# A change to a kernel

A Trainium2 kernel in raw Bass. Each change is traced through the code before it is run; then its result is given, and at the end why.

## The kernel

This version passes the check below.

~~~python
import concourse.bass as bass
from concourse import mybir
from contextlib import ExitStack
P = 128
SEQ = 256
HALF = 4
TILES = 2 * HALF
HW = HALF * P
GW = TILES * P
EPS = 1e-5
def sandwich(nc, x, A_param, B_vec, C_vec, D_vec, W_proj, b_proj, gamma, beta, W_r, W_k, W_v, mu_r, mu_k, out):
    fp32 = mybir.dt.float32
    ALU = mybir.AluOpType
    ACT = mybir.ActivationFunctionType
    AX = mybir.AxisListType.X
    tokens = x.shape[0] * x.shape[1]
    GROUPS = tokens // GW
    LAST = GROUPS - 1
    x_dram = x.rearrange("b l c -> (b l) c").rearrange("(n p) c -> p n c", p=P)
    out_dram = out.rearrange("b l c -> (b l) c").rearrange("(n p) c -> p n c", p=P)
    def column(v):
        return v.rearrange("(p a) -> p a", a=1)
    ctx = ExitStack()
    with ctx:
        def sb(name, *shape):
            return ctx.enter_context(nc.sbuf_tensor(name, [P, *shape], fp32))
        def pb(name):
            return ctx.enter_context(nc.psum_tensor(name, [P, HW], fp32))
        def sem(name):
            return ctx.enter_context(nc.semaphore(name))
        ident = sb("ident", P)
        prefix_ones = sb("prefix_ones", SEQ)
        neg_half = sb("neg_half", TILES)
        eps_tile = sb("eps_tile", TILES)
        a_col = sb("a_col", 1)
        b_col = sb("b_col", 1)
        c_col = sb("c_col", 1)
        d_col = sb("d_col", 1)
        bias_col = sb("bias_col", 1)
        bias_row = sb("bias_row", P)
        gamma_row = sb("gamma_row", P)
        beta_row = sb("beta_row", P)
        mu_rows = sb("mu_rows", 2, P)
        w_rk = sb("w_rk", 2, P)
        w_pv = sb("w_pv", 2, P)
        a_pow = sb("a_pow", 1, 8)
        pow_up = sb("pow_up", SEQ)
        pow_down = sb("pow_down", SEQ)
        pow_token = sb("pow_token", 2, P)
        mixed = sb("mixed", 4, P)
        mixed_T = sb("mixed_T", 4, P)
        pv_T = sb("pv_T", 2, P)
        sums = sb("sums", 8)
        x_all = sb("x_all", GROUPS * GW)
        xn = [sb(f"xn{h}", HW) for h in range(2)]
        xn_pow = [sb(f"xn_pow{h}", HW) for h in range(2)]
        xnT = [sb(f"xnT{h}", HW) for h in range(2)]
        conv_scaled = [sb(f"conv_scaled{h}", HW) for h in range(2)]
        conv = [sb(f"conv{h}", HW) for h in range(2)]
        gelu = [sb(f"gelu{h}", HW) for h in range(2)]
        y = [sb(f"y{h}", HW) for h in range(2)]
        ts_ = [sb(f"t_scaled{h}", HW) for h in range(2)]
        tsT = [sb(f"tsT{h}", 2, SEQ + 1) for h in range(2)]
        k_act = [sb(f"k_act{h}", HW) for h in range(2)]
        tanh = [sb(f"tanh{h}", HW) for h in range(2)]
        f = [sb(f"f{h}", HW) for h in range(2)]
        junk = sb("junk", GW)
        def stats(name):
            return {"raw": sb(f"{name}_raw", TILES, 6),
                    **{k: sb(f"{name}_{k}", TILES) for k in ("diff", "m2", "sq", "msum", "negmean", "ve", "r")}}
        Sx, Sy, St, Sf = (stats(n) for n in ("sx", "sy", "st", "sf"))
        z_var = sb("z_var", TILES)
        z_ve = sb("z_ve", TILES)
        z_r = sb("z_r", TILES)
        x_bias = sb("x_bias", TILES)
        y_shift = sb("y_shift", TILES)
        t_shift = sb("t_shift", TILES)
        f_shift = sb("f_shift", TILES)
        out_bias = sb("out_bias", TILES)
        ps_xT, ps_prefix, ps_z0, ps_z1, ps_tT, ps_k, ps_r, ps_v = (
            pb(n) for n in ("ps_xT", "ps_prefix", "ps_z0", "ps_z1", "ps_tT", "ps_k", "ps_r", "ps_v"))
        ps_z = [ps_z0, ps_z1]
        s_vecs, s_rows, s_wts = sem("vecs_loaded"), sem("rows_loaded"), sem("weights_loaded")
        s_const, s_A, s_pow, s_chain = sem("constants"), sem("A_ready"), sem("powers_ready"), sem("setup_chain")
        s_mixed, s_setupT, s_ready = sem("mixed_ready"), sem("setup_transposed"), sem("weights_ready")
        s_bias, s_filled = sem("bias_ready"), sem("filled")
        s_x0, s_x1, s_xrest = sem("x0_loaded"), sem("x1_loaded"), sem("x_rest_loaded")
        x_stats, x_moments, x_scale = sem("x_stats"), sem("x_moments"), sem("x_scale")
        xn_ready, xn_pow_ready, xT_ready, xT_copied = (sem(n) for n in (
            "xn_ready", "xn_pow_ready", "xT_ready", "xT_copied"))
        prefix_ready, scaled_ready, conv_ready, gelu_ready = (sem(n) for n in (
            "prefix_ready", "scaled_ready", "conv_ready", "gelu_ready"))
        z_ready, y_scaled, y_ready = sem("z_ready"), sem("y_scaled"), sem("y_ready")
        z_squares, z_scale = sem("z_squares"), sem("z_scale")
        y_stats, y_moments, y_scale, t_ready = (sem(n) for n in ("y_stats", "y_moments", "y_scale", "t_ready"))
        t_stats, t_moments, t_scale = sem("t_stats"), sem("t_moments"), sem("t_scale")
        ts_ready, tT_ready, tT_copied = sem("ts_ready"), sem("tT_ready"), sem("tT_copied")
        k_ready, r_ready, relu_done, k_act_ready, tanh_done, v_ready, f_ready = (sem(n) for n in (
            "k_ready", "r_ready", "relu_done", "k_act_ready", "tanh_done", "v_ready", "f_ready"))
        f_stats, f_moments, f_scale = sem("f_stats"), sem("f_moments"), sem("f_scale")
        out_partial, out_ready, stored = sem("out_partial"), sem("out_ready"), sem("stored")
        pc = {n: sem(f"pool_{n}") for n in ("x", "z", "y", "t", "f", "f_shift")}
        dc = {n: (sem(f"dve_{n}_diff"), sem(f"dve_{n}_sq")) for n in ("x", "y", "t", "f")}
        block = ctx.enter_context(nc.Block())
        def tile(t, j):
            return t[:, j * P:(j + 1) * P]
        def xa(g, j, n=1):
            return x_all[:, bass.ds(g * GW + j * P, n * P)]
        def later(eng, s, value, g):
            if not isinstance(g, int) or value > 0:
                eng.wait_ge(s, value)
        @block.sync
        def _(sp):
            sp.dma_start(x_all[:, 0:GW].rearrange("p (n c) -> p n c", c=P), x_dram[:, 0:TILES, :]).then_inc(s_x0, 16)
            sp.dma_start(x_all[:, GW:2 * GW].rearrange("p (n c) -> p n c", c=P),
                         x_dram[:, TILES:2 * TILES, :]).then_inc(s_x1, 16)
            with sp.Fori(2, GROUPS) as g:
                sp.dma_start(x_all[:, bass.ds(g * GW, GW)].rearrange("p (n c) -> p n c", c=P),
                             x_dram[:, bass.ds(g * TILES, TILES), :]).then_inc(s_xrest, 16)
            with sp.Fori(0, GROUPS) as g:
                sp.wait_ge(out_ready, g + 1)
                sp.dma_start(out_dram[:, bass.ds(g * TILES, TILES), :],
                             x_all[:, bass.ds(g * GW, GW)].rearrange("p (n c) -> p n c", c=P)).then_inc(stored, 16)
            sp.wait_ge(stored, 16 * GROUPS)
        @block.gpsimd
        def _(pool):
            g_ = nc.gpsimd
            g_.memset(ident[:], 0.0).then_inc(s_filled, 1)
            g_.memset(prefix_ones[:], 1.0).then_inc(s_filled, 1)
            g_.memset(neg_half[:], -0.5)
            g_.memset(eps_tile[:], EPS)
            for h in range(2):
                g_.memset(tsT[h][:, :, 0:1], 0.0)
            pool.wait_ge(s_filled, 2)
            g_.affine_select(out=ident[:], in_=ident[:], compare_op=ALU.not_equal, fill=1.0, base=0,
                             pattern=[[-1, P]], channel_multiplier=1)
            g_.affine_select(out=prefix_ones[:], in_=prefix_ones[:], compare_op=ALU.is_ge, fill=0.0, base=0,
                             pattern=[[1, SEQ]], channel_multiplier=-1).then_inc(s_const, 1)
            def inverse_std(s, done, g):
                g_.tensor_tensor(s["r"][:], s["ve"][:], neg_half[:], ALU.pow).then_inc(done, 1)
                g_.tensor_scalar(s["negmean"][:], s["msum"][:], -0.5, None, ALU.mult).then_inc(done, 1)
                pool.wait_ge(done, 2 * g + 2)
            def pre_scale(g):
                pool.wait_ge(x_moments, g + 1)
                later(pool, xn_ready, 2 * g, g)
                inverse_std(Sx, pc["x"], g)
                g_.tensor_tensor(x_bias[:], Sx["negmean"][:], Sx["r"][:], ALU.mult).then_inc(x_scale, 1)
            def xn_times_pow(g, h):
                n = 2 * g + h
                pool.wait_ge(xn_ready, n + 1)
                later(pool, prefix_ready, n - 1, g)
                g_.tensor_tensor(xn_pow[h][:].rearrange("p (q l) -> p q l", l=SEQ),
                                 xn[h][:].rearrange("p (q l) -> p q l", l=SEQ),
                                 pow_token[:].rearrange("p j c -> p (j c)")[:, None, :].to_broadcast([P, 2, SEQ]),
                                 ALU.mult).then_inc(xn_pow_ready, 1)
            def z_scale_of(g):
                pool.wait_ge(z_squares, g + 1)
                later(pool, y_scaled, 2 * g, g)
                g_.tensor_tensor(z_ve[:], z_var[:], eps_tile[:], ALU.add).then_inc(pc["z"], 1)
                pool.wait_ge(pc["z"], g + 1)
                g_.tensor_tensor(z_r[:], z_ve[:], neg_half[:], ALU.pow).then_inc(z_scale, 1)
            def add_beta(g, h):
                pool.wait_ge(y_scaled, 2 * g + h + 1)
                yv = y[h][:].rearrange("p (j c) -> p j c", c=P)
                g_.tensor_tensor(yv, yv, beta_row[:, None, :].to_broadcast([P, HALF, P]), ALU.add).then_inc(y_ready, 1)
            def y_scale_of(g):
                pool.wait_ge(y_moments, g + 1)
                later(pool, t_ready, g, g)
                inverse_std(Sy, pc["y"], g)
                g_.tensor_tensor(y_shift[:], Sy["negmean"][:], Sy["r"][:], ALU.mult).then_inc(y_scale, 1)
            def t_scale_of(g):
                pool.wait_ge(t_moments, g + 1)
                later(pool, ts_ready, 2 * g, g)
                g_.tensor_tensor(St["r"][:], St["ve"][:], neg_half[:], ALU.pow).then_inc(t_scale, 1)
                g_.tensor_copy(t_shift[:], y_shift[:]).then_inc(pc["t"], 1)
            def f_scale_of(g):
                pool.wait_ge(f_moments, g + 1)
                inverse_std(Sf, pc["f"], g)
                g_.tensor_tensor(f_shift[:], Sf["negmean"][:], Sf["r"][:], ALU.mult).then_inc(pc["f_shift"], 1)
                later(pool, out_ready, g, g)
                pool.wait_ge(pc["t"], g + 1)
                pool.wait_ge(pc["f_shift"], g + 1)
                g_.tensor_tensor(out_bias[:], f_shift[:], t_shift[:], ALU.add).then_inc(f_scale, 1)
            def body(g, pre=True, mid=True, back=True):
                if back:
                    t_scale_of(g - 1)
                if mid:
                    z_scale_of(g)
                if pre:
                    pre_scale(g + 1)
                if mid:
                    add_beta(g, 0)
                    add_beta(g, 1)
                if pre:
                    xn_times_pow(g + 1, 0)
                if mid:
                    y_scale_of(g)
                if pre:
                    xn_times_pow(g + 1, 1)
                if back:
                    f_scale_of(g - 1)
            pool.wait_ge(s_const, 1)
            pre_scale(0)
            pool.wait_ge(s_pow, 1)
            xn_times_pow(0, 0)
            xn_times_pow(0, 1)
            pool.wait_ge(s_rows, 16 * 5)
            body(0, back=False)
            body(1)
            with pool.Fori(2, LAST) as g:
                body(g)
            body(LAST, pre=False)
            body(GROUPS, pre=False, mid=False)
        @block.scalar
        def _(act):
            a_ = nc.scalar
            for dst, src in ((a_col, A_param), (b_col, B_vec), (c_col, C_vec), (d_col, D_vec), (bias_col, b_proj)):
                act.dma_start(dst[:], column(src)).then_inc(s_vecs, 16)
            for i, w in enumerate((W_proj, W_v)):
                act.dma_start(w_pv[:, i, :], w).then_inc(s_wts, 16)
            for i, w in enumerate((W_r, W_k)):
                act.dma_start(w_rk[:, i, :], w).then_inc(s_wts, 16)
            for dst, src in ((mu_rows[:, 0, :], mu_r), (mu_rows[:, 1, :], mu_k), (bias_row[:], b_proj),
                             (gamma_row[:], gamma), (beta_row[:], beta)):
                act.dma_start(dst, src.partition_broadcast(P)).then_inc(s_rows, 16)
            act.wait_ge(s_vecs, 16 * 5)
            a_.activation(a_pow[:, 0, 0:1], a_col[:], ACT.Sigmoid).then_inc(s_A, 1)
            def normalise(g, h):
                n = 2 * g + h
                act.wait_ge(x_scale, g + 1)
                later(act, xT_ready, n - 1, g)
                later(act, xn_pow_ready, n - 1, g)
                for j in range(HALF):
                    k = h * HALF + j
                    last = a_.activation(tile(xn[h], j), xa(g, k), ACT.Identity, bias=x_bias[:, k:k + 1],
                                         scale=Sx["r"][:, k:k + 1])
                last.then_inc(xn_ready, 1)
            def copy_xT(g, h):
                n = 2 * g + h
                act.wait_ge(xT_ready, n + 1)
                later(act, z_ready, n - 1, g)
                a_.activation(xnT[h][:], ps_xT[:], ACT.Identity, bias=bias_col[:]).then_inc(xT_copied, 1)
            def gelu_of(g, h):
                n = 2 * g + h
                act.wait_ge(conv_ready, n + 1)
                later(act, z_ready, n - 1, g)
                a_.activation(gelu[h][:], conv[h][:], ACT.Gelu).then_inc(gelu_ready, 1)
            def square_z(g):
                later(act, z_scale, g, g)
                for h in range(2):
                    act.wait_ge(z_ready, 2 * g + h + 1)
                    for j in range(HALF):
                        k = h * HALF + j
                        last = a_.activation(tile(junk, k), tile(ps_z[h], j), ACT.Square, scale=float(P) ** -0.5,
                                             accum_out=z_var[:, k:k + 1])
                last.then_inc(z_squares, 1)
            def finish(g):
                act.wait_ge(out_partial, g + 1)
                for k in range(TILES):
                    last = a_.activation(xa(g, k), xa(g, k), ACT.Identity, bias=out_bias[:, k:k + 1])
                last.then_inc(out_ready, 1)
            def copy_tT(g, h):
                n = 2 * g + h
                act.wait_ge(tT_ready, n + 1)
                later(act, r_ready, n - 1, g)
                a_.activation(tsT[h][:, :, 1:SEQ + 1], ps_tT[:].rearrange("p (q l) -> p q l", l=SEQ),
                              ACT.Copy).then_inc(tT_copied, 1)
            def relu_k(g, h):
                n = 2 * g + h
                act.wait_ge(k_ready, n + 1)
                later(act, v_ready, n - 1, g)
                a_.activation(k_act[h][:], ps_k[:], ACT.Relu).then_inc(relu_done, 1)
            def square_k(g, h):
                act.wait_ge(relu_done, 2 * g + h + 1)
                a_.activation(k_act[h][:], k_act[h][:], ACT.Square).then_inc(k_act_ready, 1)
            def tanh_r(g, h):
                n = 2 * g + h
                act.wait_ge(r_ready, n + 1)
                later(act, f_ready, n - 1, g)
                a_.activation(tanh[h][:], ps_r[:], ACT.Tanh, scale=0.5).then_inc(tanh_done, 1)
            def body(g, pre=True, mid=True, back=True, post=True):
                if mid:
                    copy_xT(g, 0)
                    gelu_of(g, 0)
                    copy_xT(g, 1)
                    gelu_of(g, 1)
                if post:
                    finish(g - 2)
                if mid:
                    square_z(g)
                if back:
                    copy_tT(g - 1, 0)
                    copy_tT(g - 1, 1)
                if pre:
                    normalise(g + 1, 0)
                if back:
                    relu_k(g - 1, 0)
                    tanh_r(g - 1, 0)
                    square_k(g - 1, 0)
                if pre:
                    normalise(g + 1, 1)
                if back:
                    relu_k(g - 1, 1)
                    tanh_r(g - 1, 1)
                    square_k(g - 1, 1)
            normalise(0, 0)
            normalise(0, 1)
            act.wait_ge(s_bias, 1)
            body(0, back=False, post=False)
            body(1, post=False)
            with act.Fori(2, LAST) as g:
                body(g)
            body(LAST, pre=False)
            body(GROUPS, pre=False, mid=False)
            finish(LAST)
        @block.vector
        def _(dve):
            v_ = nc.vector
            link_count = [0]
            def link(ins):
                link_count[0] += 1
                ins.then_inc(s_chain, 1)
                dve.wait_ge(s_chain, link_count[0])
            def moments(s, name, g, source, stats_done, moments_done, used, ready=None):
                for k in range(TILES):
                    if ready is not None and k % HALF == 0:
                        dve.wait_ge(ready, 2 * g + k // HALF + 1)
                    last = v_.bn_stats(s["raw"][:, k, :], source(k))
                last.then_inc(stats_done, 1)
                join(s, name, g, stats_done, moments_done, used)
            def join(s, name, g, stats_done, moments_done, used, eps=EPS):
                even_mean, even_m2, odd_mean, odd_m2 = (s["raw"][:, :, c] for c in (1, 2, 4, 5))
                dve.wait_ge(stats_done, g + 1)
                later(dve, used, g, g)
                v_.tensor_tensor(s["diff"][:], even_mean, odd_mean, ALU.subtract).then_inc(dc[name][0], 1)
                v_.tensor_tensor(s["msum"][:], even_mean, odd_mean, ALU.add)
                v_.scalar_tensor_tensor(s["m2"][:], even_m2, P * eps, odd_m2, ALU.add, ALU.add)
                dve.wait_ge(dc[name][0], g + 1)
                v_.scalar_tensor_tensor(s["sq"][:], s["diff"][:], 0.25, s["diff"][:], ALU.mult,
                                        ALU.mult).then_inc(dc[name][1], 1)
                dve.wait_ge(dc[name][1], g + 1)
                v_.scalar_tensor_tensor(s["ve"][:], s["m2"][:], 1.0 / P, s["sq"][:], ALU.mult,
                                        ALU.add).then_inc(moments_done, 1)
            def pre_moments(g):
                if isinstance(g, int) and g < 2:
                    dve.wait_ge((s_x0, s_x1)[g], 16)
                else:
                    dve.wait_ge(s_xrest, 16 * (GROUPS - 2))
                moments(Sx, "x", g, lambda k: xa(g, k), x_stats, x_moments, x_scale)
            def convolve(g, h):
                n = 2 * g + h
                dve.wait_ge(prefix_ready, n + 1)
                v_.tensor_tensor(conv_scaled[h][:].rearrange("p (q l) -> p q l", l=SEQ),
                                 ps_prefix[:].rearrange("p (q l) -> p q l", l=SEQ),
                                 pow_down[:, None, :].to_broadcast([P, 2, SEQ]), ALU.mult).then_inc(scaled_ready, 1)
                dve.wait_ge(scaled_ready, n + 1)
                dve.wait_ge(xT_copied, n + 1)
                later(dve, gelu_ready, n - 1, g)
                v_.scalar_tensor_tensor(conv[h][:], ps_xT[:], d_col[:], conv_scaled[h][:], ALU.mult,
                                        ALU.add).then_inc(conv_ready, 1)
            def scale_z(g, h):
                dve.wait_ge(z_scale, g + 1)
                for j in range(HALF):
                    k = h * HALF + j
                    last = v_.scalar_tensor_tensor(tile(y[h], j), tile(ps_z[h], j), z_r[:, k:k + 1], gamma_row[:],
                                                   ALU.mult, ALU.mult)
                last.then_inc(y_scaled, 1)
            def residual(g):
                dve.wait_ge(y_scale, g + 1)
                for k in range(TILES):
                    last = v_.scalar_tensor_tensor(xa(g, k), tile(y[k // HALF], k % HALF), Sy["r"][:, k:k + 1],
                                                   xa(g, k), ALU.mult, ALU.add)
                last.then_inc(t_ready, 1)
            def scale_t(g, h):
                n = 2 * g + h
                dve.wait_ge(t_scale, g + 1)
                later(dve, tT_ready, n - 1, g)
                v_.tensor_tensor(ts_[h][:].rearrange("p (j c) -> p j c", c=P),
                                 xa(g, h * HALF, HALF).rearrange("p (j c) -> p j c", c=P),
                                 St["r"][:, h * HALF:(h + 1) * HALF, None].to_broadcast([P, HALF, P]),
                                 ALU.mult).then_inc(ts_ready, 1)
            def gate(g, h):
                n = 2 * g + h
                dve.wait_ge(v_ready, n + 1)
                dve.wait_ge(tanh_done, n + 1)
                v_.scalar_tensor_tensor(f[h][:], tanh[h][:], 1.0, ps_v[:], ALU.add, ALU.mult).then_inc(f_ready, 1)
            def gate_stats(g, h):
                dve.wait_ge(f_ready, 2 * g + h + 1)
                for j in range(HALF):
                    last = v_.bn_stats(Sf["raw"][:, h * HALF + j, :], tile(f[h], j))
                if h == 1:
                    last.then_inc(f_stats, 1)
                    join(Sf, "f", g, f_stats, f_moments, f_scale, 4 * EPS)
            def add_f(g):
                dve.wait_ge(f_scale, g + 1)
                for k in range(TILES):
                    last = v_.scalar_tensor_tensor(xa(g, k), tile(f[k // HALF], k % HALF), Sf["r"][:, k:k + 1],
                                                   xa(g, k), ALU.mult, ALU.add)
                last.then_inc(out_partial, 1)
            def body(g, pre=True, mid=True, back=True):
                if mid:
                    convolve(g, 0)
                    convolve(g, 1)
                if back:
                    dve.wait_ge(t_ready, g)
                    moments(St, "t", g - 1, lambda k: xa(g - 1, k), t_stats, t_moments, t_scale)
                if pre:
                    pre_moments(g + 1)
                if back:
                    scale_t(g - 1, 0)
                    scale_t(g - 1, 1)
                if mid:
                    scale_z(g, 0)
                    scale_z(g, 1)
                if back:
                    gate(g - 1, 0)
                    gate_stats(g - 1, 0)
                if mid:
                    moments(Sy, "y", g, lambda k: tile(y[k // HALF], k % HALF), y_stats, y_moments, y_scale, y_ready)
                if back:
                    gate(g - 1, 1)
                    gate_stats(g - 1, 1)
                    add_f(g - 1)
                if mid:
                    residual(g)
            pre_moments(0)
            dve.wait_ge(s_vecs, 16 * 5)
            v_.memset(pow_up[:, 0:1], 1.0)
            link(v_.tensor_tensor(pow_down[:, SEQ - 1:SEQ], c_col[:], b_col[:], ALU.mult))
            dve.wait_ge(s_A, 1)
            for k in range(8):
                n = 1 << k
                power = a_pow[:, 0, k:k + 1]
                v_.tensor_scalar(pow_up[:, n:2 * n], pow_up[:, 0:n], power, None, ALU.mult)
                step = v_.tensor_scalar(pow_down[:, SEQ - 2 * n:SEQ - n], pow_down[:, SEQ - n:SEQ], power, None,
                                        ALU.mult)
                if k < 7:
                    step = v_.tensor_tensor(a_pow[:, 0, k + 1:k + 2], power, power, ALU.mult)
                link(step)
            v_.tensor_copy(sums[:, 7:8], pow_up[:, 0:1]).then_inc(s_mixed, 1)
            dve.wait_ge(s_rows, 16 * 5)
            link(v_.reduce_sum(sums[:, 4:5], bias_row[:], axis=AX))
            link(v_.tensor_scalar(sums[:, 5:6], sums[:, 4:5], 1.0 / P, None, ALU.mult))
            v_.tensor_scalar(bias_col[:], bias_col[:], sums[:, 5:6], None, ALU.subtract).then_inc(s_bias, 1)
            dve.wait_ge(s_wts, 16 * 4)
            mixed_pairs = mixed[:].rearrange("p (w m) c -> p w m c", m=2)
            link(v_.tensor_tensor(mixed_pairs[:, :, 0, :], w_rk[:], mu_rows[:], ALU.mult))
            link(v_.tensor_tensor(mixed_pairs[:, :, 1, :], w_rk[:], mixed_pairs[:, :, 0, :], ALU.subtract))
            link(v_.reduce_sum(sums[:, 0:4], mixed[:], axis=AX))
            link(v_.tensor_scalar(sums[:, 0:4], sums[:, 0:4], 1.0 / P, None, ALU.mult))
            v_.tensor_tensor(mixed[:], mixed[:], sums[:, 0:4, None].to_broadcast([P, 4, P]),
                             ALU.subtract).then_inc(s_mixed, 1)
            dve.wait_ge(s_setupT, 1)
            v_.tensor_copy(pow_token[:].rearrange("p j c -> p (j c)"), ps_v[:, 0:SEQ]).then_inc(s_pow, 1)
            dve.wait_ge(s_setupT, 2)
            link(v_.reduce_sum(sums[:, 4:5], ps_k[:, 0:P], axis=AX))
            link(v_.tensor_scalar(sums[:, 5:6], sums[:, 4:5], 1.0 / P, None, ALU.mult))
            v_.tensor_scalar(pv_T[:, 0, :], ps_k[:, 0:P], sums[:, 5:6], None, ALU.subtract)
            v_.tensor_copy(pv_T[:, 1, :], ps_k[:, P:2 * P])
            dve.wait_ge(s_setupT, 3)
            v_.tensor_copy(mixed_T[:].rearrange("p w c -> p (w c)"), ps_r[:]).then_inc(s_ready, 1)
            body(0, back=False)
            body(1)
            with dve.Fori(2, LAST) as g:
                body(g)
            body(LAST, pre=False)
            body(GROUPS, pre=False, mid=False)
        @block.tensor
        def _(pe):
            t_ = nc.tensor
            pe.wait_ge(s_const, 1)
            pe.wait_ge(s_mixed, 1)
            for j in range(2):
                last = t_.transpose(ps_v[:, j * P:(j + 1) * P], pow_up[:, j * P:(j + 1) * P], ident[:])
            last.then_inc(s_setupT, 1)
            pe.wait_ge(s_wts, 16 * 4)
            for j in range(2):
                last = t_.transpose(ps_k[:, j * P:(j + 1) * P], w_pv[:, j, :], ident[:])
            last.then_inc(s_setupT, 1)
            pe.wait_ge(s_mixed, 2)
            for j in range(4):
                last = t_.transpose(ps_r[:, j * P:(j + 1) * P], mixed[:, j, :], ident[:])
            last.then_inc(s_setupT, 1)
            def transpose_xn(g, h):
                n = 2 * g + h
                pe.wait_ge(xn_ready, n + 1)
                later(pe, conv_ready, n, g)
                for j in range(HALF):
                    last = t_.transpose(tile(ps_xT, j), tile(xn[h], j), ident[:])
                last.then_inc(xT_ready, 1)
            def prefix_sum(g, h):
                n = 2 * g + h
                pe.wait_ge(xn_pow_ready, n + 1)
                later(pe, scaled_ready, n, g)
                for q in range(2):
                    t_.matmul(ps_prefix[:, q * SEQ:(q + 1) * SEQ], tile(xn_pow[h], 2 * q), prefix_ones[:],
                              start=True, stop=False)
                    last = t_.matmul(ps_prefix[:, q * SEQ + P:(q + 1) * SEQ], tile(xn_pow[h], 2 * q + 1),
                                     prefix_ones[:, 0:P], start=False, stop=True)
                last.then_inc(prefix_ready, 1)
            def project(g, h):
                n = 2 * g + h
                pe.wait_ge(gelu_ready, n + 1)
                pe.wait_ge(xT_copied, n + 1)
                later(pe, y_scaled, n - 1, g)
                for j in range(HALF):
                    t_.matmul(tile(ps_z[h], j), tile(gelu[h], j), pv_T[:, 0, :], start=True, stop=False)
                    last = t_.matmul(tile(ps_z[h], j), tile(xnT[h], j), ident[:], is_transpose=True,
                                     start=False, stop=True)
                last.then_inc(z_ready, 1)
            def transpose_t(g, h):
                n = 2 * g + h
                pe.wait_ge(ts_ready, n + 1)
                later(pe, tT_copied, n, g)
                for j in range(HALF):
                    last = t_.transpose(tile(ps_tT, j), tile(ts_[h], j), ident[:])
                last.then_inc(tT_ready, 1)
            def keys(g, h):
                n = 2 * g + h
                pe.wait_ge(tT_copied, n + 1)
                later(pe, relu_done, n, g)
                k_out = ps_k[:].rearrange("p (q l) -> p q l", l=SEQ)
                t_.matmul(k_out, mixed_T[:, 2, :], tsT[h][:, :, 1:SEQ + 1], start=True, stop=False)
                t_.matmul(k_out, mixed_T[:, 3, :], tsT[h][:, :, 0:SEQ], start=False, stop=True).then_inc(k_ready, 1)
            def gates(g, h):
                n = 2 * g + h
                later(pe, tanh_done, n, g)
                for j in range(HALF):
                    q, l = j // 2, (j % 2) * P
                    t_.matmul(tile(ps_r, j), tsT[h][:, q, l + 1:l + 1 + P], mixed_T[:, 0, :], start=True, stop=False)
                    last = t_.matmul(tile(ps_r, j), tsT[h][:, q, l:l + P], mixed_T[:, 1, :], start=False, stop=True)
                last.then_inc(r_ready, 1)
            def values(g, h):
                n = 2 * g + h
                pe.wait_ge(k_act_ready, n + 1)
                later(pe, f_ready, n, g)
                for j in range(HALF):
                    last = t_.matmul(tile(ps_v, j), tile(k_act[h], j), pv_T[:, 1, :], start=True, stop=True)
                last.then_inc(v_ready, 1)
            def body(g, mid=True, back=True):
                if mid:
                    transpose_xn(g, 0)
                    prefix_sum(g, 0)
                    transpose_xn(g, 1)
                    prefix_sum(g, 1)
                    project(g, 0)
                    project(g, 1)
                if back:
                    transpose_t(g - 1, 0)
                    keys(g - 1, 0)
                    transpose_t(g - 1, 1)
                    gates(g - 1, 0)
                    keys(g - 1, 1)
                    gates(g - 1, 1)
                    values(g - 1, 0)
                    values(g - 1, 1)
            pe.wait_ge(s_ready, 1)
            body(0, back=False)
            body(1)
            with pe.Fori(2, GROUPS) as g:
                body(g)
            body(GROUPS, mid=False)
_INS = ["x", "A_param", "B_vec", "C_vec", "D_vec", "W_proj", "b_proj", "gamma", "beta",
        "W_r", "W_k", "W_v", "mu_r", "mu_k"]
def kernel(**inputs):
    import numpy as _np
    import concourse.bacc as _bacc
    from concourse import mybir as _mybir
    from concourse.bass_utils import run_bass_kernel_spmd as _run
    nc = _bacc.Bacc("TRN2", target_bir_lowering=False, num_devices=1)
    arrays, args = {}, []
    for i, name in enumerate(_INS):
        a = _np.ascontiguousarray(inputs[("L0_attn_" if i < 9 else "L0_ffn_") + name])
        arrays[f"in_{name}"] = a
        args.append(nc.dram_tensor(f"in_{name}", a.shape, _mybir.dt.from_np(a.dtype), kind="ExternalInput").ap())
    shape = inputs["L0_attn_x"].shape
    args.append(nc.dram_tensor("out_x", shape, _mybir.dt.float32, kind="ExternalOutput").ap())
    sandwich(nc, *args)
    return _run(nc, [arrays], core_ids=[0]).results[0]["out_x"]
~~~

## The check

Each version is built for the chip and then run in the instruction-level simulator with its race detector on. The run must end, and the outputs must be finite and agree with the reference within bounds. A version can fail by a data race, a semaphore race, a deadlock, NaN or inf, wrong values, a read of memory that it has not written, or a refusal by the build. The simulator fills memory that was never written with NaN and refuses most reads of bytes that still belong to an earlier tile.

## Change 1, to the kernel above

~~~diff
--- before.py
+++ after.py
@@ -170,6 +170,7 @@
                 g_.tensor_tensor(y_shift[:], Sy["negmean"][:], Sy["r"][:], ALU.mult).then_inc(y_scale, 1)
             def t_scale_of(g):
                 pool.wait_ge(t_moments, g + 1)
+                later(pool, f_scale, g, g)
                 later(pool, ts_ready, 2 * g, g)
                 g_.tensor_tensor(St["r"][:], St["ve"][:], neg_half[:], ALU.pow).then_inc(t_scale, 1)
                 g_.tensor_copy(t_shift[:], y_shift[:]).then_inc(pc["t"], 1)
@@ -181,7 +182,9 @@
                 pool.wait_ge(pc["t"], g + 1)
                 pool.wait_ge(pc["f_shift"], g + 1)
                 g_.tensor_tensor(out_bias[:], f_shift[:], t_shift[:], ALU.add).then_inc(f_scale, 1)
-            def body(g, pre=True, mid=True, back=True):
+            def body(g, pre=True, mid=True, back=True, tail=True):
+                if tail:
+                    f_scale_of(g - 2)
                 if back:
                     t_scale_of(g - 1)
                 if mid:
@@ -197,20 +200,20 @@
                     y_scale_of(g)
                 if pre:
                     xn_times_pow(g + 1, 1)
-                if back:
-                    f_scale_of(g - 1)
             pool.wait_ge(s_const, 1)
             pre_scale(0)
             pool.wait_ge(s_pow, 1)
             xn_times_pow(0, 0)
             xn_times_pow(0, 1)
             pool.wait_ge(s_rows, 16 * 5)
-            body(0, back=False)
-            body(1)
-            with pool.Fori(2, LAST) as g:
+            body(0, back=False, tail=False)
+            body(1, tail=False)
+            body(2)
+            with pool.Fori(3, LAST) as g:
                 body(g)
             body(LAST, pre=False)
             body(GROUPS, pre=False, mid=False)
+            body(GROUPS + 1, pre=False, mid=False, back=False)
         @block.scalar
         def _(act):
             a_ = nc.scalar
@@ -278,15 +281,12 @@
                 act.wait_ge(r_ready, n + 1)
                 later(act, f_ready, n - 1, g)
                 a_.activation(tanh[h][:], ps_r[:], ACT.Tanh, scale=0.5).then_inc(tanh_done, 1)
-            def body(g, pre=True, mid=True, back=True, post=True):
+            def body(g, pre=True, mid=True, back=True, tail=True):
                 if mid:
                     copy_xT(g, 0)
                     gelu_of(g, 0)
                     copy_xT(g, 1)
                     gelu_of(g, 1)
-                if post:
-                    finish(g - 2)
-                if mid:
                     square_z(g)
                 if back:
                     copy_tT(g - 1, 0)
@@ -303,16 +303,19 @@
                     relu_k(g - 1, 1)
                     tanh_r(g - 1, 1)
                     square_k(g - 1, 1)
+                if tail:
+                    finish(g - 2)
             normalise(0, 0)
             normalise(0, 1)
             act.wait_ge(s_bias, 1)
-            body(0, back=False, post=False)
-            body(1, post=False)
-            with act.Fori(2, LAST) as g:
+            body(0, back=False, tail=False)
+            body(1, tail=False)
+            body(2)
+            with act.Fori(3, LAST) as g:
                 body(g)
             body(LAST, pre=False)
             body(GROUPS, pre=False, mid=False)
-            finish(LAST)
+            body(GROUPS + 1, pre=False, mid=False, back=False)
         @block.vector
         def _(dve):
             v_ = nc.vector
@@ -381,6 +384,7 @@
                                  ALU.mult).then_inc(ts_ready, 1)
             def gate(g, h):
                 n = 2 * g + h
+                later(dve, out_partial, g, g)
                 dve.wait_ge(v_ready, n + 1)
                 dve.wait_ge(tanh_done, n + 1)
                 v_.scalar_tensor_tensor(f[h][:], tanh[h][:], 1.0, ps_v[:], ALU.add, ALU.mult).then_inc(f_ready, 1)
@@ -397,9 +401,13 @@
                     last = v_.scalar_tensor_tensor(xa(g, k), tile(f[k // HALF], k % HALF), Sf["r"][:, k:k + 1],
                                                    xa(g, k), ALU.mult, ALU.add)
                 last.then_inc(out_partial, 1)
-            def body(g, pre=True, mid=True, back=True):
+            def body(g, pre=True, mid=True, back=True, tail=True):
                 if mid:
                     convolve(g, 0)
+                if tail:
+                    gate(g - 2, 1)
+                    gate_stats(g - 2, 1)
+                if mid:
                     convolve(g, 1)
                 if back:
                     dve.wait_ge(t_ready, g)
@@ -409,18 +417,15 @@
                 if back:
                     scale_t(g - 1, 0)
                     scale_t(g - 1, 1)
+                if tail:
+                    add_f(g - 2)
                 if mid:
                     scale_z(g, 0)
                     scale_z(g, 1)
+                    moments(Sy, "y", g, lambda k: tile(y[k // HALF], k % HALF), y_stats, y_moments, y_scale, y_ready)
                 if back:
                     gate(g - 1, 0)
                     gate_stats(g - 1, 0)
-                if mid:
-                    moments(Sy, "y", g, lambda k: tile(y[k // HALF], k % HALF), y_stats, y_moments, y_scale, y_ready)
-                if back:
-                    gate(g - 1, 1)
-                    gate_stats(g - 1, 1)
-                    add_f(g - 1)
                 if mid:
                     residual(g)
             pre_moments(0)
@@ -459,12 +464,14 @@
             v_.tensor_copy(pv_T[:, 1, :], ps_k[:, P:2 * P])
             dve.wait_ge(s_setupT, 3)
             v_.tensor_copy(mixed_T[:].rearrange("p w c -> p (w c)"), ps_r[:]).then_inc(s_ready, 1)
-            body(0, back=False)
-            body(1)
-            with dve.Fori(2, LAST) as g:
+            body(0, back=False, tail=False)
+            body(1, tail=False)
+            body(2)
+            with dve.Fori(3, LAST) as g:
                 body(g)
             body(LAST, pre=False)
             body(GROUPS, pre=False, mid=False)
+            body(GROUPS + 1, pre=False, mid=False, back=False)
         @block.tensor
         def _(pe):
             t_ = nc.tensor
@@ -537,10 +544,8 @@
                 for j in range(HALF):
                     last = t_.matmul(tile(ps_v, j), tile(k_act[h], j), pv_T[:, 1, :], start=True, stop=True)
                 last.then_inc(v_ready, 1)
-            def body(g, mid=True, back=True):
-                if mid:
-                    transpose_xn(g, 0)
-                    prefix_sum(g, 0)
+            def body(g, pre=True, mid=True, back=True):
+                if mid:
                     transpose_xn(g, 1)
                     prefix_sum(g, 1)
                     project(g, 0)
@@ -551,15 +556,22 @@
                     transpose_t(g - 1, 1)
                     gates(g - 1, 0)
                     keys(g - 1, 1)
+                    values(g - 1, 0)
                     gates(g - 1, 1)
-                    values(g - 1, 0)
                     values(g - 1, 1)
+                if pre:
+                    transpose_xn(g + 1, 0)
+                    prefix_sum(g + 1, 0)
             pe.wait_ge(s_ready, 1)
+            transpose_xn(0, 0)
+            prefix_sum(0, 0)
             body(0, back=False)
             body(1)
-            with pe.Fori(2, GROUPS) as g:
+            body(2)
+            with pe.Fori(3, LAST) as g:
                 body(g)
-            body(GROUPS, mid=False)
+            body(LAST, pre=False)
+            body(GROUPS, pre=False, mid=False)
 _INS = ["x", "A_param", "B_vec", "C_vec", "D_vec", "W_proj", "b_proj", "gamma", "beta",
         "W_r", "W_k", "W_v", "mu_r", "mu_k"]
 def kernel(**inputs):
~~~

### Trace

1. The diff, in order.
 - Pool `t_scale_of` gains `later(pool, f_scale, g, g)` ahead of the `t_shift` write.
 - Pool `f_scale_of` moves from the end of body g (group g-1) to the start of body g (group g-2). It touches `Sf`, `f_shift`, `out_bias`, `f_scale`.
 - Pool peels `body(2)`, loops over `Fori(3, LAST)` and adds `body(GROUPS + 1)`.
 - Scalar `finish(g - 2)` moves to the end of the body, with the same peeling.
 - Vector `gate` gains `later(dve, out_partial, g, g)`.
 - Vector `gate(g-2,1)` and its stats go between the two convolves, and `add_f(g-2)` goes after `scale_t`. The `Sy` moments precede `gate(g-1,0)`.
 - Tensor moves `transpose_xn` and `prefix_sum` of half 0 to the end of the previous body, for g+1. `values(g-1,0)` precedes `gates(g-1,1)`.

2. Does every group appear once? For f half 1, `add_f` and `f_scale_of`, body 2 handles group 0, the loop handles 1 to LAST-3, body LAST handles LAST-2, body GROUPS handles LAST-1 and body GROUPS+1 handles LAST. `finish` has the same list. Half 0 of f runs in bodies 1 to GROUPS. Tensor half 0 of xn runs once before body 0, then as g+1 in bodies 0 to LAST-1, so groups 0 to LAST. The values of `n` rise by one when both halves are taken together. The shape of x is not printed; GROUPS must be large enough that `body(2)` and `body(LAST)` do not coincide. Names such as `s_xrest` and the old `Fori(2, LAST)` suggest many groups, but do not prove it.

3. Is `f[0]` overwritten before `add_f` reads it? In body g, `add_f(g-2)` raises `out_partial` to g-1. Then `gate(g-1,0)` waits for `out_partial` >= g-1 and writes `f[0]`. For `f[1]`, `gate(g-2,1)` waits for g-2, supplied by `add_f(g-3)` in body g-1. With g=2 the wait value is 0 and `later` drops it, as nothing precedes. With g=5, half 1 of group 3 waits for 3, reached in body 4. The added wait closes this on both halves.

4. Is `Sf["raw"]` mixed between groups? `gate_stats(g-1,0)` writes slots 0 to 3 in body g, after `join` of g-2 read all eight in the same body. Those reads precede `add_f(g-2)`, and `gate(g-1,0)` waits on its completion. Slots 4 to 7 of group g-1 come in body g+1, and `f_stats` >= g follows both halves. VectorE is strict FIFO. No slot is taken over early.

5. Are `Sf["ve"]`, `msum` and `r` safe against Pool? `join` for g-2 waits for `f_scale` >= g-2, so Pool has finished g-3. Pool writes `Sf["r"]` for g-1 after `f_moments` >= g. That join follows `gate(g-1,1)`, which waited for `out_partial` >= g-1, so `add_f(g-2)` has read the old `r`. Both directions have a semaphore.

6. Can `t_shift` change before `out_bias` uses it? In Pool body g, `f_scale_of(g-2)` reads `t_shift` of g-2 and raises `f_scale` to g-1. `t_scale_of(g-1)` waits for exactly that before copying `y_shift`. The source `y_shift` still holds g-1, since `y_scale_of(g)` comes later in the body. `pc["t"]` stands at g-1 when `f_scale_of(g-2)` asks for g-1, and the next increment is issued behind that wait. `pc["f"]` likewise runs 2, 4, 6. Values agree.

7. `out_bias` and `finish`: Pool writes group g-2 after `out_ready` >= g-2, so `finish(g-3)` is over. `finish(g-2)` waits for `out_partial` >= g-1, whose producer `add_f` had waited for `f_scale` >= g-1, so the bias is visible. The x slice of g-2 was last read by `scale_t(g-2)` in body g-1. `ts_ready` of that group leads through tT, k_act and v to the gate before `add_f`, so the in-place write is ordered.

8. Do the PSUM banks hold?
 - `transpose_xn(g+1,0)` waits for `conv_ready` >= 2g+2. `convolve(g,1)` itself waited for `xT_copied`, so both readers of `ps_xT` are done.
 - `prefix_sum(g+1,0)` waits for `scaled_ready` >= 2g+2.
 - `values(g-1,0)` waits for `f_ready` >= 2g-2, which is `gate(g-2,1)`, the last reader of `ps_v`. `values(g-1,1)` waits for 2g-1, `gate(g-1,0)`.
 - `gates(g-1,1)` waits for `tanh_done` >= 2g-1 before touching `ps_r`.
 The setup use of `ps_v`, `ps_k` and `ps_r` ends before `s_ready`, which precedes the new prologue call. The Trainium skill's bank rule, that two engines must be kept apart in a bank and quadrant, is met by these waits.

9. Could the new order deadlock? Take body 5.
 - Vector `convolve(5,0)` needs `prefix_ready` 11, from the end of tensor body 4, where `xn_ready` 11, `xn_pow_ready` 11 and `conv_ready` 10 all come from body 4 work.
 - `gate(3,1)` needs `v_ready` 8, from tensor body 4. That needed `f_ready` 7, `gate(3,0)`, in vector body 4.
 - `f_moments` 4 frees Pool `f_scale_of(3)`. Its `out_ready` >= 3 comes from `finish(2)` at the end of scalar body 4, fed by `add_f(2)` in vector body 4.
 - Pool then does `t_scale_of(4)`, vector does `scale_t` and then `add_f(3)`. No edge points to a later item on the same queue.

10. The middle of the same body: tensor `values(4,0)` needs `k_act_ready` 9, and scalar needs `k_ready` 9 and `r_ready` 9, both from tensor work issued earlier. `normalise(6,0)` stands in front of `relu_k(4,0)` and needs `x_scale` 7. Pool gives that after `z_squares` 6, and scalar `square_z(5)` precedes it. `gates(4,1)` after `values(4,0)` needs only `tanh_done` 9, which scalar issues before `square_k(4,0)`. `values(4,1)` needs `f_ready` 9. Vector reaches `gate(4,0)` after `Sy` moments, fed by Pool `add_beta(5,*)`, which requires no later tensor item. The cycle suspected here does not form.

11. Tail: vector body GROUPS performs `gate(LAST,0)`, releasing `values(LAST,1)` in tensor body GROUPS. Body GROUPS+1 gates half 1, Pool scales, `add_f(LAST)` and `finish(LAST)` follow, and `out_ready` reaches GROUPS for the last store.

12. Other reuses: `xn[0]` for g+1 waits for `xT_ready` >= 2g+1 and `xn_pow_ready` >= 2g+1. `tsT[h]` waits for `r_ready` n-1, issued after the keys of that half. `k_act[h]` waits for `v_ready` n-1. Moving `values` ahead of `gates` disturbs none of the counts, as each semaphore keeps its own sequence. No operand or allocation is new.

13. Forecast: no fault was found. The riskiest new access is `gate(g-1,0)` writing `f[0]` in the stretched pipeline, closed by `later(dve, out_partial, g, g)`; the `t_shift` copy comes next, closed by the added `f_scale` wait. What remains is the unprinted group count and a missed subtle ordering. The version should pass.

Verdict before the run: it passes the check (chance of passing: 89 in 100).

### Result

The version passed the check.

## Why change 1 passed

A near version failed with a data race:

~~~text
RaceCondition: Single-core race (core 0)
WRITE(f0) without proper synchronization with prior op READ(f0) which is DVE instruction #682, but this WRITE is only synchronized with DVE instructions through #681.
Prior Instruction I-1692 : DVE TensorScalarPtr wait:S[f_scale]>=7 out=[dt.float32@x_all_set+6144:[[8192, 128], [1, 128]]] in=[dt.float32@f0_set:[[512, 128], [1, 128]], dt.float32@sf_r_set:[[8, 128], [1, 1]], dt.float32@x_all_set+6144:[[8192, 128], [1, 128]]] op0=AluOpType.mult reverse0=False op1=AluOpType.add reverse1=False apply_transpose=False is_tensor_scalar_addr=False is_scalar_tensor_tensor=True is_tensor_tensor_scan=False negate_second_output=False 
[cut]
~~~

From that version to this one:

~~~diff
--- before.py
+++ after.py
@@ -385,4 +385,5 @@
             def gate(g, h):
                 n = 2 * g + h
+                later(dve, out_partial, g, g)
                 dve.wait_ge(v_ready, n + 1)
                 dve.wait_ge(tanh_done, n + 1)
~~~

The easiest place to break was the reuse of `f[0]`. The change puts `add_f(g - 2)` ahead of `gate(g - 1, 0)` in one vector body, with a single buffer per half. The added `later(dve, out_partial, g, g)` makes the gate wait until the whole `add_f` before it has completed.

The near version lacked only that line. Its message names a read of `f0` in x_all at offset 6144 with `wait:S[f_scale]>=7`. That is the first instruction of `add_f(6)`, since 6 × 1024 = 6144. The row of 8192 makes GROUPS 8, so the unprotected write is likely `gate(7,0)` in `body(GROUPS)`.

There `mid=False` drops `scale_z` and the `Sy` moments. In earlier bodies their `y_ready` wait leads back through Pool to `y_scaled`, raised by vector work behind `add_f`, and so covers the reads. In the last one nothing did: `v_ready` and `tanh_done` reach back only to `scale_t`, which fits "only synchronized with DVE instructions through #681". With the line, `gate(7,0)` waits for `out_partial` 7, raised by `add_f(6)`.

The deciding rule comes from the message: on VectorE, an earlier place on the queue does not count as order for a write after a read. The other carried value, `t_shift`, is held by `later(pool, f_scale, g, g)`; its removal is not run.

On a chip. No chip run of this version is shown, and a pass in the simulator leaves that open.

The trace in hindsight. The forecast was right. Step 3 decided it: it gives `out_partial` >= g-1 for `gate(g-1,0)`, which is 7 for the write in the near version. It did not notice that earlier bodies have a second cover through `y_ready`, while `body(GROUPS)` has only the new wait. Step 2 left the group count open; the 8192-element row settles it at 8. The pass also settles the deadlock doubt of steps 9 and 10 for the simulator.

To carry over. When a software-pipelined stage is moved next to the following group's writer of the same buffer, check for a completion wait between them even on one engine. Check the drained last bodies separately, where `mid=False` removes waits that covered the pair elsewhere.
